# A change to a kernel

A Trainium2 kernel in raw Bass. Each change is traced through the code before it is run; then its result is given, and at the end why.

## The inputs

The reference program's inputs, by name, type and shape:

~~~text
x: float32 [4, 256, 256]
ctx_512: float32 [4, 1601, 64]
L0_attn_wq: float32 [2048, 256]
L0_attn_wk: float32 [512, 256]
L0_attn_wv: float32 [512, 256]
L0_attn_wo: float32 [256, 2048]
L0_xattn_Wq: float32 [256, 256]
L0_xattn_Wkv_expand: float32 [512, 64]
L0_xattn_Wout: float32 [256, 256]
L0_ffn_w_gate: float32 [256, 8]
L0_ffn_w1: float32 [8, 256, 512]
L0_ffn_w3: float32 [8, 256, 512]
L0_ffn_w2: float32 [8, 512, 256]
L1_attn_Wq: float32 [256, 256]
L1_attn_Wk: float32 [256, 64]
L1_attn_Wv: float32 [256, 64]
L1_attn_Wo: float32 [256, 256]
L1_xattn_Wq: float32 [2048, 256]
L1_xattn_w_kc_q: float32 [16, 128, 192]
L1_xattn_w_kc_kv: float32 [16, 128, 64]
L1_xattn_W_qr: float32 [16, 192, 64]
L1_xattn_W_kr: float32 [16, 64, 64]
L1_xattn_Wo: float32 [256, 2048]
L1_ffn_Wq: float32 [256, 256]
L1_ffn_Wk: float32 [256, 256]
L1_ffn_Wv: float32 [256, 256]
L1_ffn_Wo: float32 [256, 256]
L1_ffn_w_ln1: float32 [256]
L1_ffn_w_ln2: float32 [256]
L1_ffn_Wr: float32 [8, 256]
L1_ffn_Wg: float32 [8, 512, 256]
L1_ffn_Wu: float32 [8, 512, 256]
L1_ffn_Wd: float32 [8, 256, 512]
~~~

## The kernel

This version passes the check below. Parts that the changes do not touch are left out, as marked.

~~~python
import itertools
import math
from contextlib import ExitStack
import concourse.bass as bass
from concourse import mybir
F32 = mybir.dt.float32
F32R = mybir.dt.float32r
BF16 = mybir.dt.bfloat16
I32 = mybir.dt.int32
U32 = mybir.dt.uint32
ALU = mybir.AluOpType
ACT = mybir.ActivationFunctionType
AX = mybir.AxisListType
P = 128
BATCH, SEQ, D = 4, 256, 256
TILES = BATCH * SEQ // P
DC = D // P
CTX, LAT = 1601, 64
# ... lines 19 to 33 left out
    def up(self, by=1):
        self.root.total += by
        return self.sem, by
    def at(self, count):
        return self.sem, self.base + count
def decoder(nc, t, out):
    with ExitStack() as top:
# ... lines 41 to 49 left out
        def alloc(scope, name, shape, dtype=F32):
            return scope.enter_context(nc.sbuf_tensor(name, shape, dtype))
        def vec(*a, **k):
            return alloc(top, *a, **k)
        psum = top.enter_context(nc.psum_tensor("bank", [P, 8, 512], F32))
        bank = [psum[:, i, :] for i in range(8)]
# ... lines 56 to 70 left out
        x_normed, xt_source, xt_turned, xt_hi, xt_lo = (
            sem(n) for n in ("x_normed", "xt_source", "xt_turned", "xt_hi", "xt_lo"))
# ... lines 73 to 159 left out
        def norm_lower(turns, b, k):
            dve.wait_ge(xt_hi, turns)
            dve.tensor_tensor(XT_lo[:, :, tok(b)], turned_view(k), XT_hi[:, :, tok(b)].bitcast(F32),
                              ALU.subtract).then_inc(xt_lo, 1)
# ... lines 164 to 185 left out
        def enter_vector(b, part):
            T = tiny[b]
# ... lines 188 to 220 left out
        def layer0_attention():
            H, G, HD = 16, 4, 128
            REP = H // G
            N = BATCH * H
            half = G * HD
            with ExitStack() as sc:
                def A(*a, **k):
                    return alloc(sc, *a, **k)
# ... lines 229 to 231 left out
                wq = [A(f"a_wq_{s}", [P, G, DC, REP * HD], F32R) for s in ("hi", "lo")]
# ... lines 233 to 239 left out
                Pm = [A(f"a_P{i}", [P, 384]) for i in range(3)]
                PT = [A(f"a_PT{i}", [P, 384]) for i in range(2)]
# ... lines 242 to 246 left out
                wq_in = [stage[1 + i].rearrange("p (g c n) -> p g c n", g=2, c=DC) for i in range(2)]
                wo_in = [stage[i].rearrange("p (h n) -> p h n", n=D) for i in range(2)]
                xT0_in, xT1_in, rope_in = signal("xT0_in"), signal("xT1_in"), signal("rope_in")
                wkv_in, wq_sem = ([signal(f"{n}_in{i}") for i in range(3)] for n in ("wkv", "wq"))
# ... lines 251 to 444 left out
                def scalar():
# ... lines 446 to 452 left out
                    def upper_wq(g):
                        act.wait_ge(*wq_sem[min(g, 2)].at(16))
                        act.copy(wq[0][:, g], wq_in[g // 2][:, g % 2]).then_inc(*wq_hi.up())
# ... lines 456 to 541 left out
                def vector():
                    def lower_wkv(i):
                        cols = KV_PARTS[i]
                        dve.wait_ge(*wkv_hi.at(i + 1))
                        dve.tensor_tensor(wkv[1][:, :, cols], kv_in[:, :, cols], wkv[0][:, :, cols].bitcast(F32),
                                          ALU.subtract).then_inc(*wkv_lo.up())
                    def lower_wq(g):
                        dve.wait_ge(*wq_hi.at(g + 1))
                        dve.tensor_tensor(wq[1][:, g], wq_in[0][:, g], wq[0][:, g].bitcast(F32),
                                          ALU.subtract).then_inc(*wq01_lo.up())
                    def rotate(x):
                        src = bank[place[x] % 2][:, :].rearrange("p (h n) -> p h n", h=2)
# ... lines 554 to 575 left out
                    def lower_o(i):
                        dve.wait_ge(*o_hi.at(i + 1))
                        dve.tensor_tensor(OT[i % 2][1][:], bank[o_bank][:, 0:256], OT[i % 2][0][:].bitcast(F32),
                                          ALU.subtract).then_inc(*o_lo.up())
# ... lines 580 to 593 left out
                    dve.tensor_tensor(XT_lo[:, :, tok(0)], xT[:, :, tok(0)], XT_hi[:, :, tok(0)].bitcast(F32),
                                      ALU.subtract).then_inc(*x0_lo.up())
# ... lines 596 to 626 left out
                def gpsimd():
                    def lower_x(b):
                        pool.wait_ge(*x0_hi.at(b + 1))
                        pool.tensor_tensor(XT_lo[:, :, tok(b)], xT[:, :, tok(b)], XT_hi[:, :, tok(b)].bitcast(F32),
                                           ALU.subtract).then_inc(*x_lo.up())
                    def lower_wq(g):
                        pool.wait_ge(*wq_hi.at(g + 1))
                        pool.tensor_tensor(wq[1][:, g], wq_in[g // 2][:, g % 2], wq[0][:, g].bitcast(F32),
                                           ALU.subtract).then_inc(*wq_lo.up())
                    def lower_wo(h4):
                        at, to = slice(4 * (h4 % 2), 4 * (h4 % 2) + 4), slice(4 * h4, 4 * h4 + 4)
                        pool.wait_ge(*wo_hi.at(h4 + 1))
                        pool.tensor_tensor(wo[1][:, to], wo_in[h4 // 2][:, at], wo[0][:, to].bitcast(F32),
                                           ALU.subtract).then_inc(*wo_lo.up())
# ... lines 641 to 644 left out
                    def lower_k(b, gp):
# ... lines 646 to 648 left out
                        pool.tensor_tensor(kT[1][b % 2][:, to, :], t1[turn_of["k", n] % 2][:],
                                           kT[0][b % 2][:, to, :].bitcast(F32), ALU.subtract).then_inc(*k_lo.up())
                    def lower_q(k):
                        pool.wait_ge(*q_hi.at(k + 1))
                        pool.tensor_tensor(qT[k % 4][1][:], t1[turn_of["q", k] % 2][:], qT[k % 4][0][:].bitcast(F32),
                                           ALU.subtract).then_inc(*q_lo.up())
# ... lines 655 to 661 left out
                    for i in range(N + 4):
# ... lines 663 to 680 left out
                        if i in SPLIT_BESIDE:
                            kind, n = SPLIT_BESIDE[i]
                            if kind == "wq":
# ... lines 684 to 703 left out
        def prefetch(phase):
            landings[phase] = [signal(f"landed{i}") for i in range(len(LANDINGS[phase]))]
            for (key, index, at), s in zip(LANDINGS[phase], landings[phase]):
                src = t[key] if index is None else t[key][index]
                if len(src.shape) == 3:
                    src = src.rearrange("p a b -> p (a b)")
                elif len(src.shape) == 4:
                    src = src.rearrange("p a b c -> p (a b c)")
                sp.dma_start(landing[:, at:at + src.shape[1]], src).then_inc(*s.up(16))
# ... lines 713 to 715 left out
        def set_spares(n):
            row_dram, sum_dram = scratch[n]
            if n == "c":
                sp.dma_start(rows32[:, 0, :], t["spare"]).then_inc(spare_in, 16)
                sp.wait_ge(spare_in, 16)
            for e in range(EXPERTS + 1):
# ... lines 722 to 728 stand in the diff
            U = heads // 4
            N = BATCH * U
            rep = heads // kv_heads
            gap = 32 - hd
            slot = 32 + gap
            kc = 1 if packed_context else DC
            kvw = kv_heads * hd
            turns_in = 4 * (block - 1)
            turns_out = 4 * block
            wq_at, wk_at, wv_at = 0, DC * D, DC * D + kc * D
            with ExitStack() as sc:
                def A(n, *a, **k):
                    return alloc(sc, f"{name}_{n}", *a, **k)
                wq = [A(f"wq_{x}", [P, DC, D], F32R) for x in ("hi", "lo")]
                wk = [A(f"wk_{x}", [P, kc, D], F32R) for x in ("hi", "lo")]
                wv = [A(f"wv_{x}", [P, kc, kvw], F32R) for x in ("hi", "lo")]
# ... lines 745 to 747 left out
                V = [A(f"V{i}", [P, 2, kv_heads, slot]) for i in range(2)]
                ones = A("ones", [P, slot])
                NM = [A(f"nm{i}", [P, 2, P]) for i in range(PER)]
                if wall:
                    PT = [landing[:, 12 * P * i:12 * P * (i + 1)].rearrange("p (a j n) -> p a j n", a=3, j=4) for i in range(2)]
                else:
                    PT = [A(f"PT{i}", [P, 3, 4, P])[:] for i in range(2)]
# ... lines 755 to 764 left out
                wq_in, wk_in, wv_in = weight_in(wq_at, DC, D), weight_in(wk_at, kc, D), weight_in(wv_at, kc, kvw)
                A_BANK, B_BANK, OUT_BANK, SIDE = 0, 3, 6, 7
                outs, sums = bank[OUT_BANK][:, 0:SEQ], bank[OUT_BANK][:, SEQ:2 * SEQ]
                TILES_OF = ((0, 0), (1, 0), (1, 1))
                wo_in = signal("wo_in0")
                w_hi, w_lo = signal("w_hi"), signal("w_lo")
# ... lines 771 to 773 left out
                q_kept, k_kept, v_kept = signal("q_kept"), signal("k_kept"), signal("v_kept")
# ... lines 775 to 777 left out
                TURN_BANK = B_BANK + 1
                if U == 4:
                    BESIDE = [[("k", 1, SIDE)], [("turn", -2, TURN_BANK), ("v", 1, SIDE)], [("out", -1, SIDE)], [("q", 2, SIDE)]]
                    PARTS = [[(-2, 2), (-2, 3)], [], [], [(-1, 0), (-1, 1)]]
                else:
                    BESIDE = [[], [], [("out", -1, SIDE)], [("q", 1, SIDE)], [("k", 1, SIDE)], [("v", 1, SIDE)],
                              [("turn", -1, TURN_BANK)], []]
                    PARTS = [[], [], [], [(-1, 0), (-1, 1)], [(-1, 2), (-1, 3)], [], [], []]
# ... lines 786 to 792 stand in the diff
                        last = [("turn", BATCH - 2, TURN_BANK)]
                    return [(kind, b + d, k) for kind, d, k in BESIDE[u]
                            if 0 <= b + d < BATCH - (2 if U == 4 and kind == "turn" else kind == "turn")] + last + (
                        ahead.beside(i, SIDE) if ahead else [])
                def by_vector(b):
                    return U == 8 or b == 0
                def place(block, j):
                    return (j, block) if j < 3 else (block, 3)
# ... lines 801 to 807 left out
                def enters(i):
                    if not entering:
                        return [(carried[i], k) for k in range(4)] if 0 <= i < len(carried) else []
                    if i == FIRST:
                        return [(entering[0], p) for p in (3, 4)]
# ... lines 813 to 815 left out
                def enter_turns(i):
                    if not entering:
                        return [(carried[i - 1], TURN_BANK)] if 1 <= i <= len(carried) else []
                    if i == FIRST:
                        return [(entering[0], TURN_BANK)]
                    return [(2, TURN_BANK)] if i == 2 else [(3, TURN_BANK)] if i == 6 else []
                def turned(n):
                    return SIDE if U == 8 and n == 1 else B_BANK + 2
                def unit(n):
                    b, u = divmod(n, U)
                    return b, u, u % PER
                def sync():
                    sp.wait_ge(*before)
                    sp.dma_start(wo[:], t[f"{name}_wo"]).then_inc(*wo_in.up(16))
                    sp.wait_ge(*w_lo.at(3))
                    prefetch(following)
# ... lines 832 to 837 left out
                def tensor():
# ... lines 839 to 841 left out
                    def x_products(b, c, cols, w):
                        hi, lo = XT_hi[:, c, cols], XT_lo[:, c, cols]
                        return [(hi, w[0]), (hi, w[1]), (lo, w[0])]
# ... lines 845 to 848 left out
                    def project_q(b, k):
                        pe.wait_ge(*w_lo.at(1))
# ... lines 851 to 857 left out
                    def project_k(b, k):
                        pe.wait_ge(*w_lo.at(2))
# ... lines 860 to 868 left out
                    def project_v(b, k):
                        pe.wait_ge(*w_lo.at(3))
# ... lines 871 to 900 left out
                    def side_taken(kind, b, k):
                        if kind == "q":
                            pe.wait_ge(*q_kept.at(PER * (b + 1)))
                        elif kind == "k":
                            pe.wait_ge(*k_kept.at(PER * (b + 1)))
# ... lines 906 to 931 left out
                    def score(n, block, j, keys_first):
                        b, u, x = unit(n)
                        i, kt = TILES_OF[block]
                        lane_j = slice(32 * j, 32 * j + 32)
                        q, k = Q[b % 2][lane_j, u, i * P:(i + 1) * P], K[b % 2][lane_j, u, kt * P:(kt + 1) * P]
                        at, col = place(block, j)
                        o = bank[(B_BANK if keys_first else A_BANK) + at][:, col * P:(col + 1) * P]
                        return mm(o, k if keys_first else q, q if keys_first else k, keys_first and j == 3, True)
                    def scores(n0, n1):
                        if n0 is not None:
                            b, u, x = unit(n0)
                            pe.wait_ge(*q_kept.at(PER * b + x + 1))
                            pe.wait_ge(*k_kept.at(PER * b + x + 1))
# ... lines 945 to 950 left out
                        for block in range(3):
                            if n0 is not None:
                                for j in range(3):
                                    last = score(n0, block, j, False)
                            if n1 is not None:
                                last = score(n1, block, 3, True)
                        last.then_inc(half_scored.sem, 1)
                        pe.wait_ge(half_scored.sem, half_scored.step())
                        for block in range(3):
                            if n1 is not None:
                                for j in range(3):
                                    last = score(n1, block, j, True)
                            if n0 is not None:
                                first = score(n0, block, 3, False)
# ... lines 965 to 968 left out
                    def values(n):
                        b, u, x = unit(n)
                        p, v = PT[n % 2], V[b % 2]
                        first, final = x == 0, x == PER - 1
                        at = gap - hd * x
# ... lines 974 to 977 left out
                        if first and n >= PER:
                            pe.wait_ge(*o_made.at(n // PER))
                        for into in (outs, sums):
                            for kt in range(2):
                                for j in range(4):
                                    h = (4 * u + j) // rep
                                    w = v[:, kt, h, at:at + 32] if into is outs else ones[:, at:at + 32]
                                    o = into[32 * j:32 * j + 32, kt * P:2 * P]
                                    x = (p[:, 2, 3, :] if kt else p[:, 0:2, 3, :]) if j == 3 else (
                                        p[:, j, 2, :] if kt else p[:, j, 0:2, :])
# ... lines 988 to 994 stand in the diff
                            for x in beside(i):
                                side(*x)
                        if n0 is not None:
                            if n0 >= 1:
                                pe.wait_ge(*maxed.at(n0))
                            mask_queries()
                        if i == FIRST:
                            warm(spare[1], B_BANK + 2)
                        if n1 is not None:
                            for x in beside(i - 1):
                                if x[2] == TURN_BANK:
                                    side_taken(*x)
                            for b, k in enter_turns(i - 1):
                                pe.wait_ge(xt_lo, turns_in + b + 1)
# ... lines 1009 to 1014 stand in the diff
                        if 0 <= i - 1 < N:
                            values(i - 1)
                        if 0 <= i + 1 < N and (i != 0 or U == 8):
                            turn_maxima(i + 1)
                        if i == FIRST:
                            continue
                        if U == 8 and i <= 0:
                            pe.wait_ge(*k_kept.at(PER))
                            warm(8, B_BANK + 1 if i < 0 else OUT_BANK)
                        if i >= 0 and enter_turns(i):
                            pe.wait_ge(*exped.at(i + 1))
                        for b, k in enter_turns(i):
                            if entering:
# ... lines 1028 to 1031 left out
                        for x in beside(i):
                            if x[2] == TURN_BANK:
# ... lines 1034 to 1042 left out
                def scalar():
                    def upper(dst, src):
                        act.wait_ge(*landings[name][0].at(16))
                        act.copy(dst, src).then_inc(*w_hi.up())
                    def keep_q(b, k):
# ... lines 1048 to 1050 left out
                        src = bank[k].rearrange("p (c n) -> p c n", c=DC)
                        for x in range(PER):
                            act.activation(Q[b % 2][:].rearrange("p (c x) n -> p c x n", c=DC)[:, :, x, :], src, ACT.Copy,
                                           scale=lanes[:, lane + x:lane + x + 1]).then_inc(*q_kept.up())
                    def keep_k(b, k):
# ... lines 1056 to 1060 left out
                        src = bank[k].rearrange("p (c n) -> p c n", c=DC)
                        for x in range(PER):
                            act.activation(K[b % 2][:].rearrange("p (c x) n -> p c x n", c=DC)[:, :, x, :], src, ACT.Identity,
                                           bias=lanes[:, lane + PER + x:lane + PER + x + 1],
                                           scale=lanes[:, lane + x:lane + x + 1]).then_inc(*k_kept.up())
                    def keep_v(b, k):
# ... lines 1067 to 1071 left out
                        for i in range(2):
                            last = act.copy(V[b % 2][:, i, :, gap:gap + hd],
                                            bank[k][:, i * kvw:(i + 1) * kvw].rearrange("p (h d) -> p h d", d=hd))
                        last.then_inc(*v_kept.up())
                    def exponentials(n):
# ... lines 1077 to 1079 left out
                        act.activation(PT[n % 2].rearrange("p a j n -> p (a j n)"),
                                       psum[:, B_BANK:B_BANK + 3, :].rearrange("p a n -> p (a n)"), ACT.Exp,
                                       scale=scale).then_inc(*exped.up())
                    def side(kind, b, k):
# ... lines 1084 to 1089 left out
                        elif kind == "turn":
                            if middle:
                                scaled_scalar(turns_out + b + 1, b, k, DC)
                            else:
                                norm_scalar(turns_out + b + 1, b, k)
# ... lines 1095 to 1106 stand in the diff
                        if routing and i == 1:
                            routing.gate_scalar()
                        if routing and routing.capped and i == N:
                            routing.squash(0)
# ... lines 1111 to 1113 left out
                        if entering:
# ... lines 1115 to 1117 left out
                        for b, k in enter_turns(i):
                            if entering:
# ... lines 1120 to 1130 left out
                def vector():
                    def lower(dst, src, hi, n):
                        dve.wait_ge(*w_hi.at(n))
                        dve.tensor_tensor(dst, src, hi.bitcast(F32), ALU.subtract).then_inc(*w_lo.up())
                    def keep_q(b, k):
# ... lines 1136 to 1140 left out
                        src = bank[k].rearrange("p (c n) -> p c n", c=DC)
                        for x in range(PER):
                            dve.tensor_scalar(Q[b % 2][:].rearrange("p (c x) n -> p c x n", c=DC)[:, :, x, :], src,
                                              lanes[:, lane + x:lane + x + 1], None, ALU.mult).then_inc(*q_kept.up())
                    def maxima(n):
                        x = n % PER
                        at = hd * ((x + 1) % PER)
                        dve.wait_ge(*scored0.at(n + 1))
                        if n < PER:
# ... lines 1150 to 1162 left out
                    def normalise(m):
                        b, c = divmod(m, DC)
                        dve.wait_ge(*valued.at(PER * (m + 1)))
# ... lines 1166 to 1191 left out
                    def norm_part(b, part):
                        if part == 0:
                            dve.wait_ge(*added.at(b + 1))
                        if middle:
                            rms_vector(b, tiny[b], part, normed[b])
# ... lines 1197 to 1210 stand in the diff
                                for b, part in enters(i):
                                    enter_vector(b, part)
                            for x in beside(i):
                                side(*x)
# ... lines 1215 to 1218 left out
                        for b, k in enter_turns(i):
                            if entering:
# ... lines 1221 to 1223 left out
                        if PER <= i <= N and i % PER == 0:
                            normalise(i // PER - 1)
                        for x in beside(i) if i > FIRST else []:
                            side(*x)
                        for b, part in enters(i) if i > FIRST else []:
                            if entering:
# ... lines 1230 to 1238 left out
                def gpsimd():
                    def select(n):
                        p = PT[n % 2]
                        pool.wait_ge(*exped.at(n + 1))
                        for blocks, pattern in ((p[:, :, 0:3:2, :], [[0, 3], [0, 2], [1, P]]), (p[:, 0:3:2, 3, :], [[0, 2], [1, P]])):
# ... lines 1244 to 1249 stand in the diff
                    for x in range(PER):
                        pool.memset(NM[x][:], 0.0).then_inc(*cleared.up())
                    pool.memset(ones[:], 0.0).then_inc(*cleared.up())
                    pool.wait_ge(*cleared.at(2 + PER + 1))
                    pool.memset(ones[:, gap:gap + hd], 1.0).then_inc(*ones_made.up())
# ... lines 1255 to 1272 left out
        class Routing:
            ROUTE_BANK, RANK_BANK = (1, 6, 5), (2, 7, 0)
            TOP, W2, DW = range(D + 1, D + 4)
            def __init__(self, scope, name, block, payload, capped):
                def A(n, *a, **k):
                    return alloc(scope, f"{name}_{n}", *a, **k)
                self.name, self.turns_in, self.payload = name, 4 * (block - 1), payload
                self.gate = [A(f"gate_{x}", [P, DC, EXPERTS], F32R) for x in ("hi", "lo")]
# ... lines 1281 to 1307 left out
            def gate_gpsimd(self):
                landed, route_in = landings[self.name], self.route_in
                pool.wait_ge(*self.g_hi.at(1))
                pool.tensor_tensor(self.gate[1][:], self.gate_stage, self.gate[0][:].bitcast(F32),
                                   ALU.subtract).then_inc(*self.g_lo.up())
# ... lines 1313 to 1359 left out
            def choose(self, g):
# ... lines 1361 to 1371 left out
                if self.capped:
                    self.then(dve.tensor_reduce(self.red[:, 0, at], self.key[:, at, :], AX.X, ALU.max))
                    dve.tensor_tensor(self.key[:, at, :], self.key[:, at, :], wide(self.red[:, 0, at], E),
                                      ALU.subtract).then_inc(*self.shifted.up())
# ... lines 1376 to 1380 left out
                if not self.capped:
                    dve.tensor_tensor(self.w12[:, at, :], self.best[:, at, 0:2], wide(self.best[:, at, 0], 2),
                                      ALU.subtract).then_inc(*self.shifted.up())
# ... lines 1384 to 1424 left out
        def experts(name, block, wall, wall_in, routing, before, following, middle=False):
# ... lines 1426 to 1434 left out
            with ExitStack() as sc:
                def A(n, *a, **k):
                    return alloc(sc, f"{name}_{n}", *a, **k)
# ... lines 1438 to 1470 left out
                def sync():
                    sp.wait_ge(*before)
# ... lines 1473 to 1499 left out
                def tensor():
# ... lines 1501 to 1511 left out
                    def up(i, at, which):
                        o = bank[(G_BANK, U_BANK)[which][i % 2]]
                        if which == 0:
                            pe.wait_ge(*xT_kept.at(i + 1))
                            if i >= 2:
                                pe.wait_ge(*silued.at(i - 1))
                        elif i >= 2:
                            pe.wait_ge(*multiplied.at(i - 1))
                        for c in range(DC):
                            last = mm(o, xT[i % 2][:, c, :], flat[:, bass.DynSlice(at + (which * NW + c * INTER), INTER)],
                                      c == 0, c == DC - 1)
                        last.then_inc(*(raised if which else gated).up())
# ... lines 1524 to 1540 left out
                    pe.wait_ge(*before)
# ... lines 1542 to 1571 left out
                def scalar():
# ... lines 1573 to 1595 left out
                    act.wait_ge(*before)
# ... lines 1597 to 1621 left out
                def vector():
# ... lines 1623 to 1659 left out
                    def last_norms():
# ... lines 1661 to 1676 left out
                        for b in range(BATCH):
                            n = 2 * b
                            dve.tensor_scalar(X[:, n, :], X[:, n, :], mean_var[:, n, 0:1], scales[:, n:n + 1],
                                              ALU.subtract, ALU.mult).then_inc(*even_normed.up())
                    dve.wait_ge(*before)
# ... lines 1682 to 1732 left out
        class Latent:
# ... lines 1734 to 1740 left out
                def A(n, *a, **k):
                    return alloc(scope, f"e_{n}", *a, **k)
# ... lines 1743 to 1768 left out
                def A(n, *a, **k):
                    return alloc(scope, f"e_{n}{i}", *a, **k)
# ... lines 1771 to 1840 left out
            def taken(self, kind, n):
# ... lines 1842 to 1849 left out
                else:
                    pe.wait_ge(*self.q_kept.at(n + 1))
            def upper_kv(self, b):
                act.wait_ge(*self.x_roped.at(b + 1))
                act.copy(self.kvb[b][:, :, 0:LAT], self.roped[b % 2][:]).then_inc(*self.kv_hi.up())
                if b == 0:
                    act.copy(self.KTb[:, :, CTX:CTX + 1], signs[:, 7:8].unsqueeze(2).broadcast_to([P, BATCH, 1])).then_inc(*self.padded.up())
# ... lines 1857 to 1865 left out
            def upper_q(self, h, o):
# ... lines 1867 to 1869 left out
                act.copy(self.wq[h % 2][0][:], o[:, 0:DC * self.QW].rearrange("p (c n) -> p c n", c=DC)).then_inc(*self.wq_hi.up())
            def upper_r(self, h, o):
                act.wait_ge(*self.r_folded.at(h + 1))
                if h >= 2:
                    act.wait_ge(*self.q_absorbed.at(BATCH * (h - 1)))
# ... lines 1875 to 1878 left out
            def keep_q(self, m, o):
# ... lines 1880 to 1882 left out
                act.copy(self.r0[m % 2].rearrange("p c n -> p (c n)"), o[0:self.HALFQ, :]).then_inc(*self.q_kept.up())
            def upper_z(self, m):
                act.wait_ge(*self.q_roped.at(m + 1))
                if m >= 2:
                    act.wait_ge(*self.q_absorbed.at(m - 1))
# ... lines 1888 to 1900 left out
            def lower_q(self, h, o):
                hi, lo = self.wq[h % 2]
                dve.wait_ge(*self.wq_hi.at(h + 1))
                dve.tensor_tensor(lo[:], o[:, 0:DC * self.QW].rearrange("p (c n) -> p c n", c=DC), hi[:].bitcast(F32),
                                  ALU.subtract).then_inc(*self.wq_lo.up())
            def lower_r(self, h, o):
                hi, lo = self.w2[h % 2]
                dve.wait_ge(*self.w2_hi.at(h + 1))
                dve.tensor_tensor(lo[:], o[0:self.HALFQ, 0:2 * P].rearrange("p (c n) -> p c n", c=2), hi[:].bitcast(F32),
                                  ALU.subtract).then_inc(*self.w2_lo.up())
            def lower_o(self, h, o):
                hi, lo = self.wf[h % 2]
                dve.wait_ge(*self.wf_hi.at(h + 1))
                dve.tensor_tensor(lo[:], o[:, 0:D], hi[:].bitcast(F32), ALU.subtract).then_inc(*self.wf_lo.up())
# ... lines 1915 to 1941 left out
            def lower_kv(self, b):
                pool.wait_ge(*self.kv_hi.at(b + 1))
                pool.tensor_tensor(self.kvb[b][:, :, LAT:P], self.roped[b % 2][:], self.kvb[b][:, :, 0:LAT].bitcast(F32),
                                   ALU.subtract).then_inc(*self.kv_lo.up())
            def rope_q(self, m):
                v, x1, x2 = self.r0[m % 2], self.r1[m % 2], self.r2[m % 2]
                pool.wait_ge(*self.q_kept.at(m + 1))
# ... lines 1949 to 1956 left out
            def lower_z(self, m):
                hi, lo = self.qr[m % 2]
                pool.wait_ge(*self.z_hi.at(m + 1))
                pool.tensor_tensor(lo[:], self.r1[m % 2], hi[:].bitcast(F32), ALU.subtract).then_inc(*self.z_lo.up())
# ... lines 1961 to 1973 left out
        def latent_attention(latent, before, following):
            H, HALFQ = 16, latent.HALFQ
            LAG = 3
            PT_BUFS = LAG + 1
            PIECES = (304, 496, 496, CTX - 1296)
# ... lines 1979 to 1983 left out
            KTb, kvb, w2, qr = latent.KTb, latent.kvb, latent.w2, latent.qr
            wq_lo, w2_lo, wf_lo, q_proj, q_kept = latent.wq_lo, latent.w2_lo, latent.wf_lo, latent.q_proj, latent.q_kept
            q_roped, z_lo, q_absorbed = latent.q_roped, latent.z_lo, latent.q_absorbed
            with ExitStack() as sc:
                def A(n, *a, **k):
# ... lines 1989 to 1994 stand in the diff
                wf = latent.wf = [[A(f"wf{i}_{x}", [P, D], F32R) for x in ("hi", "lo")] for i in range(2)]
                qk = [[A(f"qk{i}_{x}", [P, SEQ], F32R) for x in ("hi", "lo")] for i in range(2)]
                qk_hi, qk_lo = S_("qk_hi"), S_("qk_lo")
                scored, maxed, exped = S_("scored"), S_("maxed"), S_("exped")
                turned, pt_hi, pt_lo, attended = S_("turned"), S_("pt_hi"), S_("pt_lo"), S_("attended")
# ... lines 2000 to 2006 stand in the diff
                def keys_of(g):
                    return min(2, KT - 2 * g), min(P, CTX - 2 * g * P)
                def sync():
                    sp.wait_ge(*before)
                    for h in range(1, H):
                        if h >= 2:
                            sp.wait_ge(*latent.o_folded.at(h - 1))
                        latent.fetch(h)
                        if h == H // 2:
                            prefetch(following)
                def tensor():
# ... lines 2018 to 2022 left out
                    def fold_q(h):
                        latent.fold_q(h, aux_bank())
                        free[0] = wq_lo.at(h + 1)
                    def fold_r(h):
                        latent.fold_r(h, aux_bank())
                        free[0] = w2_lo.at(h + 1)
                    def fold_o(h):
                        latent.fold_o(h, aux_bank())
                        free[0] = wf_lo.at(h + 1)
                    def project_q(m):
                        latent.project_q(m, aux_bank())
                        free[0] = q_kept.at(m + 1)
                    def absorb_q(m):
# ... lines 2036 to 2042 left out
                        last.then_inc(*q_absorbed.up())
                        free[0] = qk_lo.at(m + 1)
                    def score(u, i, j):
                        s, k, o = 8 * u + 4 * i + j, qk[u % 2], bank[score_bank[j]]
                        if i == 0 and j == 0:
                            pe.wait_ge(*qk_lo.at(u + 1))
                            if u == 0:
                                pe.wait_ge(*latent.k_kept.at(latent.QUADS * BATCH + 1))
                                pe.wait_ge(*latent.padded.at(1))
                                pe.wait_ge(*q_kept.at(2))
# ... lines 2053 to 2059 left out
                    def turn(u, g):
                        at, p = GROUPS * u + g, Pm[u % 2]
# ... lines 2062 to 2072 left out
                    def attend(u, g):
# ... lines 2074 to 2076 left out
                        if g == 0:
                            if u == 0:
                                pe.wait_ge(*latent.kv_lo.at(BATCH))
# ... lines 2080 to 2098 left out
                    pe.wait_ge(*before)
# ... lines 2100 to 2132 left out
                def scalar():
# ... lines 2134 to 2137 left out
                    def upper_qk(m):
                        act.wait_ge(*q_absorbed.at(m + 1))
# ... lines 2140 to 2162 left out
                    act.wait_ge(*before)
# ... lines 2164 to 2196 left out
                def vector():
                    def lower_qk(m):
                        dve.wait_ge(*qk_hi.at(m + 1))
                        dve.tensor_tensor(qk[m % 2][1][:], bank[aux][:, 0:SEQ], qk[m % 2][0][:].bitcast(F32),
                                          ALU.subtract).then_inc(*qk_lo.up())
# ... lines 2202 to 2216 left out
                    def lower_pt(u, g):
                        at = GROUPS * u + g
                        n, rows = keys_of(g)
                        hi, lo = (x[0:rows, 0:n, :] for x in PT[at % PT_BUFS])
                        dve.wait_ge(*pt_hi.at(at + 1))
                        dve.tensor_tensor(lo, bank[tb_bank[at % 2]][0:rows, 0:n * SEQ].rearrange("p (c n) -> p c n", c=n),
                                          hi.bitcast(F32), ALU.subtract).then_inc(*pt_lo.up())
                    def lower_context(u):
                        dve.wait_ge(*cx_hi.at(u + 1))
                        dve.tensor_tensor(cx[u % 2][1][:], bank[ctx_bank][:, 0:SEQ], cx[u % 2][0][:].bitcast(F32),
                                          ALU.subtract).then_inc(*cx_lo.up())
                    def add(u):
# ... lines 2229 to 2233 left out
                        else:
                            dve.wait_ge(*x_added.at(u - BATCH + 1))
# ... lines 2236 to 2239 left out
                        last.then_inc(*x_added.up())
                    dve.wait_ge(*before)
# ... lines 2242 to 2244 left out
                    latent.lower_o(0, bank[aux])
                    for i in range(N + 3):
                        u, v, w, after = a_unit(i), a_unit(i - 1), a_unit(i - 2), a_unit(i + 1)
                        h, quarter = i // BATCH + 1, i % BATCH
                        for step in range(8):
# ... lines 2250 to 2260 left out
                            if step == 6 and h < H and quarter < 3:
                                (latent.lower_q, latent.lower_r, latent.lower_o)[quarter](h, bank[aux])
# ... lines 2263 to 2272 left out
                            if i == N - 1 and step >= 3:
                                if step == 3:
                                    dve.wait_ge(*x_added.at(N - BATCH + 1))
# ... lines 2276 to 2278 left out
                            if i == N and step == 7:
                                dve.wait_ge(*x_added.at(N - BATCH + 2))
# ... lines 2281 to 2284 left out
                def gpsimd():
                    latent.rope_q(1)
                    latent.lower_z(1)
                    for i in range(N):
                        for step in range(8):
                            if step == 4 and i + 2 < N:
                                latent.rope_q(i + 2)
                            if step == 7 and i + 2 < N:
                                latent.lower_z(i + 2)
                sync()
                tensor()
# ... lines 2296 to 2302 stand in the diff
            routing = Routing(scope, "c", 2, X_wide, 30.0)
            after_b = narrow_attention("b", 1, 16, 16, 16, 0, after_a, "c", packed_context=True, wall=("c_w", wall, wall_in),
                                       routing=routing, spare=(10, 0))
            after_c = experts("c", 2, wall, wall_in, routing, after_b, "d")
        with ExitStack() as scope:
            latent = Latent(scope)
# ... lines 2309 to 2319 stand in the diff
    import numpy as np
    f = np.float32
    k, q = np.arange(P)[None, :], np.arange(P)[:, None]
    cut = lambda keep: np.where(keep, 0, MASKED).astype(f)
    j = np.arange(192)[None, :]
# ... lines 2325 to 2337 left out
    def latent(length, dim):
# ... lines 2339 to 2341 left out
    sq, cq = latent(SEQ, 192)
    ropeq = np.stack([cq[:, :96].T, cq[:, 96:].T, -sq[:, :96].T, sq[:, 96:].T], 1)
    sk, ck = latent(CTX, LAT)
    sk = np.concatenate([-sk[:, :32], sk[:, 32:]], 1)
    pad = np.zeros((KT * P - CTX, LAT), f)
    ropek = np.stack([np.concatenate([a, pad]).reshape(KT, P, LAT).transpose(1, 0, 2) for a in (ck, sk)], 1)
    lanes = []
    for hd in (16, 8):
        per = 32 // hd
        row = np.arange(P) % 32
        lanes += [(row // hd == x).astype(f) for x in range(per)]
        lanes += [(row == hd * ((x + 1) % per)).astype(f) for x in range(per)]
# ... lines 2354 to 2359 left out
    at = np.zeros((P, ROUTE), np.float32)
# ... lines 2361 to 2369 left out
    at = np.zeros((P, D + 4), np.int32)
    at[:, D] = BATCH * SEQ + np.arange(P)
    return at.view(np.float32)
def layouts(i):
# ... lines 2374 to 2391 left out
    wq = rows(i["L0_attn_wq"].T).reshape(P, DC, 2, 2, 512)
# ... lines 2393 to 2395 left out
    wk, wv = i["L0_xattn_Wkv_expand"][:D].T, i["L0_xattn_Wkv_expand"][D:].T
# ... lines 2397 to 2414 left out
    wq = i["L1_xattn_Wq"].reshape(16, P, D)
# ... lines 2416 to 2433 left out
~~~

## The check

Each version is built for the chip and then run in the instruction-level simulator with its race detector on. The run must end, and the outputs must be finite and agree with the reference within bounds. A version can fail by a data race, a semaphore race, a deadlock, NaN or inf, wrong values, a read of memory that it has not written, or a refusal by the build. The simulator fills memory that was never written with NaN and refuses most reads of bytes that still belong to an earlier tile.

## Change 1, to the kernel above

~~~diff
--- before.py
+++ after.py
@@ -722,7 +722,7 @@
                 sp.dma_start(row_dram[e * REGION:(e + 1) * REGION].rearrange("(n p) d -> p n d", p=P),
                              rows32[:, 0:1, :].broadcast_to([P, REGION // P, D + 4])).then_inc(spares_set[n][0], 16)
             sp.dma_start(sum_dram[BATCH * SEQ:], rows32[:, 0, 0:D]).then_inc(spares_set[n][0], 16)
-        def narrow_attention(name, block, hd, heads, kv_heads, lane, before, following, carried=(3,), entering=(),
+        def narrow_attention(name, block, hd, heads, kv_heads, lane, before, following, carried=(3,), entering=(), opened=None,
                              packed_context=None, middle=False, wall=None, routing=None, ahead=None, spare=(0, 0)):
             scale = float(hd) ** -0.5
             PER = 32 // hd
@@ -786,7 +786,7 @@
                 FIRST, LAST = -2, N + 1
                 def beside(i):
                     if i == FIRST:
-                        return [("q", 0, SIDE), ("k", 0, OUT_BANK), ("v", 0, B_BANK)]
+                        return [("q", 0, TURN_BANK if opened else SIDE), ("k", 0, OUT_BANK), ("v", 0, B_BANK)]
                     b, u = divmod(i, U)
                     last = [("out", BATCH - 1, SIDE)] if i == LAST else []
                     if U == 4 and i == N:
@@ -988,7 +988,8 @@
                                     last = mm(o, w, x, first and into is outs and kt == 0, final)
                         last.then_inc(*valued.up())
                     warm(spare[0], B_BANK + 2)
-                    pe.wait_ge(*before)
+                    if not opened:
+                        pe.wait_ge(*before)
                     for i in range(FIRST, LAST + 1):
                         n0, n1 = (n if 0 <= n < N else None for n in (i + 2, i))
                         if i == FIRST:
@@ -1009,6 +1010,8 @@
                         if n0 is not None or n1 is not None:
                             scores(n0, n1)
                         if i == FIRST:
+                            if opened:
+                                pe.wait_ge(*before)
                             if entering:
                                 enter_tensor(*enter_turns(FIRST)[0])
                             warm(9, B_BANK + 2)
@@ -1095,12 +1098,16 @@
                         elif kind not in ("q", "out"):
                             ahead.scalar(kind, b, k)
                     act.wait_ge(*before)
+                    if opened:
+                        act.wait_ge(*opened)
                     upper(wq[0][:], wq_in)
                     if packed_context:
                         act.wait_ge(ctx_in, 16)
                         act.copy(ctx_hi[:], ctx_stage).then_inc(*ctx_hi_done.up())
                     upper(wk[0][:], wk_in)
                     upper(wv[0][:], wv_in)
+                    if opened:
+                        act.wait_ge(*before)
                     for i in range(FIRST, LAST + 1):
                         if 0 <= i < N:
                             exponentials(i)
@@ -1197,14 +1204,16 @@
                         else:
                             norm_vector(b, tiny[b], part)
                     dve.wait_ge(*before)
-                    lower(wq[1][:], wq_in, wq[0][:], 1)
+                    if not opened:
+                        lower(wq[1][:], wq_in, wq[0][:], 1)
                     if packed_context:
                         dve.wait_ge(*ctx_hi_done.at(1))
                         dve.wait_ge(const_in, 48)
                         dve.scalar_tensor_tensor(ctx_parts[:], ctx_hi[:].bitcast(F32), signs[:, 4:5], ctx_stage,
                                                  ALU.mult, ALU.add).then_inc(*ctx_packed.up())
-                    lower(wk[1][:], wk_in, wk[0][:], 2)
-                    lower(wv[1][:], wv_in, wv[0][:], 3)
+                    if not opened:
+                        lower(wk[1][:], wk_in, wk[0][:], 2)
+                        lower(wv[1][:], wv_in, wv[0][:], 3)
                     for i in range(FIRST, LAST + 1):
                         if i == FIRST:
                             if entering:
@@ -1244,6 +1253,11 @@
                             last = pool.affine_select(blocks, blocks, pattern=pattern, compare_op=ALU.is_ge, fill=0.0, base=0,
                                                       channel_multiplier=-1)
                         last.then_inc(*selected.up())
+                    if opened:
+                        pool.wait_ge(*opened)
+                        for n, (dst, src, hi) in enumerate(((wq[1], wq_in, wq[0]), (wk[1], wk_in, wk[0]), (wv[1], wv_in, wv[0]))):
+                            pool.wait_ge(*w_hi.at(n + 1))
+                            pool.tensor_tensor(dst[:], src, hi[:].bitcast(F32), ALU.subtract).then_inc(*w_lo.up())
                     pool.wait_ge(*before)
                     for i in range(2):
                         pool.memset(V[i][:], 0.0).then_inc(*cleared.up())
@@ -1989,6 +2003,7 @@
                     return alloc(sc, f"e_{n}", *a, **k)
                 def S_(n):
                     return signal(n)
+                Pm = [A(f"P{i}", [P, 2, CTX]) for i in range(2)]
                 latent.add_buffers(sc, 1)
                 for x, n in ((latent.r1, "r1"), (latent.r2, "r2")):
                     x.append(A(n, [HALFQ, 2, SEQ])[:])
@@ -2000,7 +2015,6 @@
                 cx_hi, cx_lo, put_out, x_added = S_("cx_hi"), S_("cx_lo"), S_("put_out"), S_("x_added")
                 def a_unit(i):
                     return i if 0 <= i < N else None
-                Pm = [A(f"P{i}", [P, 2, CTX]) for i in range(2)]
                 PT = [[A(f"PT{i}_{x}", [P, 2, SEQ], F32R) for x in ("hi", "lo")] for i in range(PT_BUFS)]
                 st = [A(f"st{i}", [P, 2, 8]) for i in range(4)]
                 cx = [[A(f"cx{i}_{x}", [P, SEQ], F32R) for x in ("hi", "lo")] for i in range(2)]
@@ -2296,7 +2310,7 @@
                 scalar()
                 vector()
                 gpsimd()
-                return x_added.at(N)
+                return x_added.at(N), q_absorbed.at(N)
         after_a = layer0_attention()
         with ExitStack() as scope:
             wall, wall_in = alloc(scope, "c_wall", [P, EXPERTS, 3 * DC * 512]), signal("wall_in")
@@ -2309,11 +2323,11 @@
             with ExitStack() as passing:
                 latent.roped = [alloc(passing, f"e_roped{i}", [P, KT, LAT]) for i in range(2)]
                 after_d = narrow_attention("d", 3, 8, 32, 8, 4, after_c, "e", carried=(1, 2, 3), ahead=latent, spare=(12, 5))
-            after_e = latent_attention(latent, after_d, "f")
+            after_e, absorbed_e = latent_attention(latent, after_d, "f")
         with ExitStack() as scope:
             wall, wall_in = alloc(scope, "g_wall", [P, EXPERTS, 3 * DC * 512]), signal("wall_in")
             routing = Routing(scope, "g", 6, rows32, None)
-            after_f = narrow_attention("f", 5, 16, 16, 16, 0, after_e, "g", entering=(1, 2, 3),
+            after_f = narrow_attention("f", 5, 16, 16, 16, 0, after_e, "g", entering=(1, 2, 3), opened=absorbed_e,
                                        middle=True, wall=("g_w", wall, wall_in), routing=routing, spare=(11, 0))
             experts("g", 6, wall, wall_in, routing, after_f, None, middle=True)
 def tables():
~~~

### Trace

1. The hunks in order.
- H1: `narrow_attention` gains `opened=None`.
- H2: at FIRST, q of batch 0 goes to `TURN_BANK` when opened, else to `SIDE`.
- H3: the tensor program drops its leading `pe.wait_ge(*before)` when opened.
- H4: that wait returns at FIRST, after `scores` and before `enter_tensor`.
- H5: scalar adds a wait on `opened` before the three uppers and a second wait on `before` after them.
- H6: vector skips the three `lower` calls when opened.
- H7: Pool waits `opened`, then makes the three low halves, each incrementing `w_lo`, ahead of its `before` wait and memsets.
- H8, H9: `Pm` moves to the front of the e scope.
- H10: `latent_attention` also returns `q_absorbed.at(N)`.
- H11: the caller unpacks it and passes it to "f" only.

2. H1, H10, H11: are the names bound? `q_absorbed = latent.q_absorbed` is local to `latent_attention`, and N is used there already. The one printed caller unpacks two values. For "b" and "d", `opened` stays None, so every new branch takes its old side. Closed.

3. Shapes for "f": hd=16 and heads=16 give PER=2, U=4, N=16. Banks: A_BANK 0, B_BANK 3, OUT_BANK 6, SIDE 7, TURN_BANK = B_BANK + 1 = 4. FIRST = -2.

4. H5: does ACT start early, onto memory that e still uses? The context line `act.wait_ge(*before)` still stands ahead of `act.wait_ge(*opened)`. ACT therefore writes `wq[0]` only after x_added reached its last count, as in the old version. The later second wait is already satisfied. No early write here.

5. H7: does Pool write `wq[1]` early? Each instruction follows `pool.wait_ge(*w_hi.at(n + 1))`, and w_hi comes from ACT's uppers, which follow `before`. So Pool's writes are also after e's end. The operands are `wq[1]` (F32R), the landing view and `wq[0]` bitcast to F32, all in SBUF. The Trainium skill's ban on GpSimd touching PSUM is not met, and `lower_wo` on Pool has the same form. The landing bytes have arrived: `upper` waits on `landings[name][0].at(16)` before it increments w_hi.

6. Who increments `w_lo` in f? Only Pool, three times, in the order 1, 2, 3; DVE's three are skipped. The users `project_q` (at 1), `project_k` (at 2), `project_v` (at 3) and `sync` (at 3) find the same totals. No wait can be met by two sources.

7. Could PT, which lies on `landing`, be overwritten while Pool reads `wv_in`? PT[0] spans columns 0 to 1535 and wv lies at 1024 to 1535. `exponentials(0)` follows the scores, and PE issues v's projection, with `w_lo.at(3)`, before `scores(0, None)`. That covers Pool's last read.

8. Deadlock? Pool waits on ACT, ACT on `before` and the landing DMA. PE waits on `w_lo`. DVE no longer waits on w_hi. The memsets of V, NM and ones come later, but nothing printed in ACT's uppers waits on `cleared`. No cycle is visible.

9. H3: PE without `before`. Its first instruction after `warm(spare[0], B_BANK + 2)` is the FIRST side q, and `project_q` opens with `pe.wait_ge(*w_lo.at(1))`. By steps 4 and 5 that count implies `before`, so banks 4, 6 and 3 are no longer in e's use. The leading warm already preceded the wait. No new exposure to e.

10. H8, H9: `Pm` is 2·1601·4 = 12,808 bytes each; the total in the scope is unchanged, only addresses move. `Pm` now overlies part of what d and `passing` freed, `roped` included. Is Pool's `lower_kv`, which reads `roped`, done before e fills `Pm`? The lines that place `lower_kv` and fill `Pm` are left out. The printed lines do not settle this.

11. H2: who uses bank 4 in the opening trip? PE's FIRST trip issues q(0) into bank 4, k(0) into 6, v(0) into 3, then `mask_queries`, `warm`, `scores(0, None)`, the wait on `before`, and `enter_tensor(*enter_turns(FIRST)[0])`. `enter_turns(-2)` is `[(entering[0], TURN_BANK)]` = (1, 4). So the turn of batch 1 is written into the bank that has just held q(0). The old code had q(0) in bank 7, apart from the turn.

12. Who reads q(0) from bank 4? `by_vector(0)` is true, so DVE's `keep_q`: for x in 0, 1 one `dve.tensor_scalar` from `src = bank[k]`, each incrementing `q_kept`. Both read the whole 512 columns of bank 4. The bank is free only at q_kept = 2.

13. What does PE wait for before the turn? `scores(0, None)` has b=0, x=0, so `pe.wait_ge(*q_kept.at(PER * b + x + 1))` is q_kept 1, and k_kept 1. That orders the first read only. `half_scored` is PE's own. `before` is e's count and says nothing of f's `keep_q`.

14. Could a DVE signal that `enter_tensor` waits on cover the second read? In DVE's FIRST trip `enter_vector(b, part)` for parts 3 and 4 is issued before `for x in beside(i): side(*x)`. Whatever these parts signal is therefore issued ahead of `keep_q`, and cannot show that `keep_q` x=1 has finished. k_kept comes from ACT, which does not order DVE either.

15. Could `side_taken`, which waits `q_kept.at(PER * (b + 1))` = 2, stand between? Its printed call for TURN_BANK is under `n1 is not None`, which fails at i = -2, and runs over `beside(i - 1)`. The tail loop that tests `x[2] == TURN_BANK` comes after `if i == FIRST: continue`. Neither reaches q(0) in time. The bodies of `enter_tensor`, `mask_queries` and lines 945 to 950 are left out; a wait for q_kept 2 there is not visible.

16. What follows: PE's write to bank 4 and DVE's second read of bank 4, in the same quadrants, have no printed order. The Trainium skill's PSUM page says a TensorE write against a VectorE read of one bank and quadrant must be guarded by semaphore, or it collides and the read comes back wrong. In time the second read is short and may well end first, but nothing states it.

17. Weighing. The moved weight split holds, since ACT's retained `before` wait covers it. The `Pm` move cannot be decided from the print. The fault that stands is bank 4: two reads of q(0), one waited for, then the batch 1 turn into the same bank. It is unordered on every schedule as far as the printed lines go, so a race report on that bank is the forecast. A pass would need a wait in the left-out lines.

Verdict before the run: it fails with a data race (chance of passing: 36 in 100).

### Result

The version failed with a data race.

~~~text
PsumBankConflict: PSUM bank conflict (core 0): PE WRITE(bank) and the earlier DVE READ(bank) both use PSUM bank 4, partitions 0-31, and nothing orders them: the earlier instruction is DVE instruction #2860 and engine PE is only synchronized with DVE instructions through #2859.
Prior Instruction I-29444 : DVE TensorScalarPtr out=[dt.float32@f_q0_set+256:[[1024, 128], [512, 2], [1, 256]]] in=[dt.float32@bank_set+2048:[[4096, 128], [1, 512]], dt.float32@lanes_set+1:[[12, 128], [1, 1]]] op0=AluOpType.mult reverse0=False op1=AluOpType.bypass reverse1=False apply_transpose=False is_tensor_scalar_addr=False is_scalar_tensor_tensor=False is_tensor_tensor_scan=False negate_second_output=False  update:S[q_kept]++1
Current Instruction I-28103 :  PE Matmult wait:S[xt_source]>=2 out=[dt.float32@bank_set+2048:[[4096, 128], [1, 128]]] in=[dt.float32@ident_set:[[128, 128], [1, 128]], dt.float32@normed_set+520:[[2080, 128], [1, 128]]] start_tensor_calc=True stop_tensor_calc=True is_transpose=True tile_size=(128, 128) tile_position=(0, 0) 
~~~

## Trying a fix

Steps 11 to 16 found this. DVE #2860 (I-29444) is the second `keep_q` read of bank 4, #2859 the last DVE instruction ordered; I-28103 is the turn's transpose. H2 set it off. PE needs `q_kept` at PER before `enter_tensor` at FIRST.

~~~diff
--- before.py
+++ after.py
@@ -1013,4 +1013,5 @@
                             if opened:
                                 pe.wait_ge(*before)
+                                pe.wait_ge(*q_kept.at(PER))
                             if entering:
                                 enter_tensor(*enter_turns(FIRST)[0])
~~~

The added wait counts both `tensor_scalar` reads, so the transpose into bank 4 follows them. It should not deadlock: DVE needs only the q(0) projection, which PE issued earlier, and parts 3 and 4 of `enter_vector` do not wait for the turn as far as printed. The count PER is 2, and q of batch 1 is projected later. The moved `Pm` over `roped` remains the main hidden risk, and left-out readers of bank 4 the lesser one. Chance of passing: 83 in 100.

The patched version passed the check.

The run confirms that ordering PE after `keep_q`'s second read ends the report and that no second fault shows; the patched version was not run on a chip. The patch cures the fault: `q_kept` at 2 is the second read's own increment. ACT's retained `act.wait_ge(*before)` ahead of `opened` still holds the weight split until e's last count, so the run does not test a split that starts while e still runs.

## Why change 1 failed

The rule is that a TensorE write into a PSUM bank must be ordered after every earlier read of that bank by another engine in the same 32-partition quadrants, whichever columns the two use. Before the change q(0) went to `SIDE`, so the turn never met it, and the wait for the first read was enough for what PE did next.

A chip is exposed too: the Trainium skill's PSUM page says the hardware does not arbitrate a TensorE write against a VectorE read of one bank and quadrant, but raises an error and mostly gives the reader wrong data. Whether the two would overlap in time there was not tried.

The trace in hindsight. Steps 11 to 15 decided it and hold. Step 13 found the wait one count short, and step 14 ruled out cover from `enter_vector`.

Step 15 left open the bodies of `enter_tensor` and `mask_queries` and lines 945 to 950; the failure settles that no wait there covers the second read. Step 10 left the `Pm` move open. The patched version changes nothing about `Pm` and passes, so the check finds no fault there. On a chip this is not run.

To carry over. When a change moves a result into a PSUM bank that a later write reuses, count every read of that bank in the quadrants written and check that the writer is ordered after all of them, by a wait for the last increment or by another path, and not only after the first one that its own inputs need.
